# A change to a kernel

A Trainium2 kernel in raw Bass. Each change is traced through the code before it is run; then its result is given, and at the end why.

## The inputs

From the reference program:

~~~python
kernel_name = 'mk_pixart_seq_d2_seqx_r4_1ea5ff'
~~~

The reference program's inputs, by name, type and shape:

~~~text
x: float32 [4, 512, 256]
cond_1024: float32 [4, 256]
ctx_768: float32 [4, 64, 192]
L0_xcond_n1_w: float32 [256, 512]
L0_xcond_n1_b: float32 [512]
L0_xcond_n2_w: float32 [256, 512]
L0_xcond_n2_b: float32 [512]
L0_xcond_n3_w: float32 [256, 512]
L0_xcond_n3_b: float32 [512]
L0_xcond_q1: float32 [256, 1024]
L0_xcond_k1: float32 [256, 1024]
L0_xcond_v1: float32 [256, 1024]
L0_xcond_o1_w: float32 [1024, 256]
L0_xcond_o1_b: float32 [256]
L0_xcond_q2: float32 [256, 1024]
L0_xcond_k2: float32 [192, 1024]
L0_xcond_v2: float32 [192, 1024]
L0_xcond_o2_w: float32 [1024, 256]
L0_xcond_o2_b: float32 [256]
L0_xcond_ff_w1: float32 [256, 2048]
L0_xcond_ff_b1: float32 [2048]
L0_xcond_ff_w2: float32 [1024, 256]
L0_xcond_ff_b2: float32 [256]
L1_xcond_ln1_w: float32 [256]
L1_xcond_ln1_b: float32 [256]
L1_xcond_g1_w: float32 [256, 256]
L1_xcond_g1_b: float32 [256]
L1_xcond_b1_w: float32 [256, 256]
L1_xcond_b1_b: float32 [256]
L1_xcond_ln2_w: float32 [256]
L1_xcond_ln2_b: float32 [256]
L1_xcond_g2_w: float32 [256, 256]
L1_xcond_g2_b: float32 [256]
L1_xcond_b2_w: float32 [256, 256]
L1_xcond_b2_b: float32 [256]
L1_xcond_sa_wq: float32 [256, 1024]
L1_xcond_sa_wkv: float32 [256, 2048]
L1_xcond_sa_wo: float32 [1024, 256]
L1_xcond_sa_bo: float32 [256]
L1_xcond_ca_lnc_w: float32 [192]
L1_xcond_ca_lnc_b: float32 [192]
L1_xcond_ca_wq: float32 [256, 1024]
L1_xcond_ca_wkv: float32 [192, 2048]
L1_xcond_ca_wo: float32 [1024, 256]
L1_xcond_ca_bo: float32 [256]
L1_xcond_ff_w1: float32 [256, 1024]
L1_xcond_ff_b1: float32 [1024]
L1_xcond_ff_w2: float32 [1024, 256]
L1_xcond_ff_b2: float32 [256]
~~~

## The kernel

This version passes the check below. Parts that the changes do not touch are left out, as marked.

~~~python
import concourse.bass as bass
import numpy as np
from concourse import mybir
from contextlib import ExitStack
F32 = mybir.dt.float32
F32R = mybir.dt.float32r
ALU = mybir.AluOpType
ACT = mybir.ActivationFunctionType
AX = mybir.AxisListType
B, N, D = 4, 512, 256
H, DH = 16, 64
J, DC = 64, 192
P = 128
TT = N // P
KT = D // P
HP = H // 2
CP = DC // 2
JT = N // P
TILES = 2 * TT
FT = 4 * D // P
LNS = 5
EPS = 1e-5
SCALE = DH ** -0.5
SUBLAYERS = ["self0", "cross0", "ff0", "self1", "cross1", "ff1"]
LN_OF = [0, 1, 2, 3, 3, 4]
PAIR = 2
JOBS = [(k, which) for k in range(6) for which in range(PAIR)]
SCORE_BANKS = [0, 1, 2, 3]
OUT_BANKS = [1, 2, 3, 2]
OUT_READ = {0: 0, 1: 1, 2: 4, 3: 3}
TRANSPOSE_BANKS = [4, 5]
O_BANK = 6
PROJ_BANK = 7
def build(nc, a, out):
    ctx = ExitStack()
    nc.disable_value_cache = True
    def sb(name, shape, dtype=F32):
        return ctx.enter_context(nc.sbuf_tensor(name, shape, dtype))
    def split(name, shape):
        return [sb(f"{name}_{part}", shape, F32R) for part in ("high", "low")]
    def sem(name):
        return ctx.enter_context(nc.semaphore(name))
# ... lines 43 to 87 left out
    q_stack = [sb(f"q_stack{i}", [P, 2, N], F32R) for i in range(2)]
    k_stack = [sb(f"k_stack{i}", [P, 2, N], F32R) for i in range(2)]
    k_high = [sb(f"k_high{i}", [P, N], F32R) for i in range(2)]
    v_s = [sb(f"v_s{i}", [P, JT, P]) for i in range(2)]
    o_whole = [t[:, :, :].rearrange("p j d -> p (j d)") for t in v_s]
# ... lines 93 to 96 left out
    bank = [ctx.enter_context(nc.psum_tensor(f"bank{i}", [P, 512], F32)) for i in range(8)]
# ... lines 98 to 110 left out
    def nth(k, which, b):
        return b * 6 + (2 * k - 5 * which)
    class Signals:
        pass
    sig = []
    for k, name in enumerate(SUBLAYERS):
# ... lines 117 to 126 left out
        else:
# ... lines 128 to 146 left out
            if k in (0, 3):
                s.k_proj = sem(f"{name}_k_proj")
                s.q_high = sem(f"{name}_q_high")
                s.k_high = sem(f"{name}_k_high")
                s.k_crossed = sem(f"{name}_k_crossed")
            else:
                s.shifted = sem(f"{name}_shifted")
# ... lines 154 to 162 left out
    OWN, OTHER = [slice(0, DH), slice(DH, P)], [slice(DH, P), slice(0, DH)]
    SWAP = [i ^ 1 for i in range(32)]
    block = ctx.enter_context(nc.Block())
    CONSTS = [(ident, "ident"), (cond_t, "cond_t"), (ada_w, "ada_w"), (ada_vec, "ada_vec"),
# ... lines 167 to 169 left out
    def full(t):
        return t[tuple(slice(None) for _ in t.shape)]
    @block.sync
    def _(sp):
        def load_pair(k, slot, s):
            if k in (0, 3):
                sp.dma_start(w_qkv[slot][:, :, :, :], a[f"w_qkv{k // 3}"][s, :, :, :, :])\
                    .then_inc(sig[k].w[slot], 16)
            else:
                sp.dma_start(w_xq[slot][:, :, :], a[f"w_xq{k // 3}"][s, :, :, :])\
                    .then_inc(sig[k].w[slot], 16)
        def load_kv(k, slot, s):
            sp.dma_start(w_xkv[slot][:, :, :, :], a[f"w_xkv{k // 3}"][s, :, :, :, :])\
                .then_inc(sig[k].w_kv[slot], 16)
        def load_x(which, b):
            sp.dma_start(xs[which][:, :, :], a["x"][b, :, :].rearrange("(t p) d -> p t d", p=P))\
                .then_inc(x_arrived[which], 16)
# ... lines 187 to 196 left out
        def load_w_out(k):
            sp.dma_start(w_out[:, :, :], a[f"w_out{k}"]).then_inc(w_out_in, 16)
        load_w_out(0)
        sp.dma_start(w_ff[2][:, :, :], a["w_ff0"]).then_inc(w_ff_in, 16)
        for first_b in range(0, B, PAIR):
            for k, which in JOBS:
                b = first_b + which
                if k in (0, 1, 3, 4):
# ... lines 205 to 213 left out
                    nxt = k if which == 0 else (k + 3) % 6
                    if not (k >= 3 and b == B - 1):
                        for u in range(2):
                            sp.wait_ge(used, (b * HP + HP - 1 + u) * each)
                            load_pair(nxt, u, u)
                            if cross:
                                sp.wait_ge(sig[k].v_proj, b * HP + HP - 1 + u)
                                load_kv(nxt, u, u)
                if which == 0 and not (k == 5 and b + PAIR > B - 1):
                    sp.wait_ge(w_out_split, (first_b // PAIR * 6 + k + 1) * 8)
                    load_w_out((k + 1) % 6)
                if (k, which) == (3, 0):
                    sp.wait_ge(sig[2].up, (first_b + PAIR) * FT)
                    sp.dma_start(w_ff[5], a["w_ff1"]).then_inc(w_ff_in, 16)
                if (k, which) == (0, 0) and first_b:
                    sp.wait_ge(sig[5].up, first_b * FT)
                    sp.dma_start(w_ff[2][:, :, :], a["w_ff0"]).then_inc(w_ff_in, 16)
# ... lines 231 to 239 left out
    def _(pool):
# ... lines 241 to 254 left out
        def norm_std(k, which, b):
            pool.wait_ge(row_stats, nth(k, which, b) * 8 + 8)
            pool.tensor_tensor(rstd[:, :, :], mv[:, :, 1:2], eps[:, :, :], ALU.add)\
                .then_inc(row_rstd, 1)
            pool.wait_ge(row_rstd, nth(k, which, b) * 2 + 1)
            pool.tensor_tensor(rstd[:, :, :], rstd[:, :, :], half[:, :, :], ALU.pow)\
                .then_inc(row_rstd, 1)
        def add_bias(k, which, b):
            x = xs[which]
            pool.wait_ge(normed, nth(k, which, b) * TT + TT)
            for t in range(TT):
                pool.tensor_tensor(x[:, t, :], x[:, t, :], out_bias[:, k, :], ALU.add)\
                    .then_inc(biased, 1)
        def round_to(high, raw):
            nothing = zero[:, 0:1]
            if len(raw.shape) == 3:
                nothing = nothing.unsqueeze(2)
            return pool.tensor_tensor(high, raw, nothing.to_broadcast(list(raw.shape)), ALU.add)
        def split_pair(k, g, par, second, fresh=False):
# ... lines 274 to 287 left out
        def split_w_out(k, pp, c):
            pool.wait_ge(w_out_in, pp * 96 + (k + 1) * 16)
            if k:
                pool.wait_ge(out_proj_done, nth(k, 0, pp * PAIR) * TT)
            tiles = slice(c * 2, c * 2 + 2) if isinstance(c, int) else bass.ds(c * 2, 2)
            raw, *part = (t[:, tiles, :] for t in (w_out, *w_out_parts))
            round_to(part[0], raw).then_inc(w_out_split, 1)
            pool.wait_ge(w_out_split, pp * 48 + c * 2 + (8 * k + 1))
            pool.tensor_tensor(part[1], raw, part[0], ALU.subtract).then_inc(w_out_split, 1)
        def rotate(k, par, n, g):
            s = sig[k]
            pool.wait_ge(s.q_rot if n == 0 else s.k_rot, g * 2 + 2)
            at = 2 * (n if k == 3 else par)
            pool.tensor_tensor(rot[:, at + 1, :], rot[:, at + 1, :], rope_sin[:, :], ALU.mult)\
                .then_inc(s.pool, 1)
            pool.wait_ge(s.pool, g * 2 + (1 + n) if k == 3 else g + 1)
            dst = rot[:, 2 * n, :] if k == 3 else q_t[par][:, :]
            done = s.q if k == 4 else s.q_sum if n == 0 else s.k_sum
            pool.tensor_tensor(dst, rot[:, at, :], rot[:, at + 1, :], ALU.add).then_inc(done, 1)
        def rotate_pair(k, g, par):
            if k in (3, 4):
                rotate(k, par, 0, g)
            if k == 3:
                rotate(k, par, 1, g)
        def low_of_inner(s, m, g, tmp):
            pool.tensor_tensor(inner_parts[1][:, m, :], tmp, inner_parts[0][:, m, :], ALU.subtract)\
                .then_inc(s.inner, 1)
        def o_low(k, sx, g, par):
            pool.wait_ge(sig[k].o_high, g * 2 + 2)
            low_of_inner(sig[k], sx, g, o_whole[par])
        def first_splits(nxt, which_pair):
            if nxt and nxt[0] % 3 != 2:
                k, which, b = nxt
                if not which_pair:
                    split_pair(k, b * HP, 0, False, which == 0)
                else:
                    split_pair(k, b * HP + 1, 1, True, which == 0)
        def self_attention(job, nxt, pp):
            k, which, b = job
            g = b * HP
            rotate_pair(k, g + 1, 1)
            split_pair(k, g + 2, 0, False)
            if nxt:
                norm_std(*nxt)
            rotate_pair(k, g + 2, 0)
            split_pair(k, g + 3, 1, True)
            with pool.Fori(0, 2) as i:
                for u in range(2):
                    rotate_pair(k, b * HP + i * 2 + (u + 3), 1 - u)
                    split_pair(k, b * HP + i * 2 + (u + 4), u, u == 1)
                    if which == 0:
                        split_w_out(k, pp, i * 2 + u)
            rotate_pair(k, g + 7, 1)
            first_splits(nxt, 0)
            first_splits(nxt, 1)
            if nxt:
                add_bias(*nxt)
# ... lines 345 to 368 left out
        def feed_forward(job, nxt, pp):
            k, which, b = job
            if nxt:
                norm_std(*nxt)
            if which == 0:
                for c in range(4):
                    split_w_out(k, pp, c)
            first_splits(nxt, 0)
            first_splits(nxt, 1)
            if nxt:
                add_bias(*nxt)
# ... lines 380 to 393 left out
    def over_pairs(eng, b, body, end):
        body(0, b * HP, 0, True, False)
        with eng.Fori(0, 3) as i:
            body(i * 2 + 1, b * HP + i * 2 + 1, 1, False, False)
            body(i * 2 + 2, b * HP + i * 2 + 2, 0, False, False)
        body(HP - 1, b * HP + (HP - 1), 1, False, True)
        end(b * HP + HP)
    def over_cross_pairs(eng, b, body, end):
        body(0, b * HP, 0, True, False, True)
        with eng.Fori(0, 2) as i:
            for u in range(2):
                body(i * 2 + (u + 1), b * HP + i * 2 + (u + 1), 1 - u, False, False, True)
        body(5, b * HP + 5, 1, False, False, True)
        body(6, b * HP + 6, 0, False, False, False)
        body(7, b * HP + 7, 1, False, True, False)
        end(b * HP + HP)
    def over_jobs(eng, begin, start, run, finish):
        with eng.Fori(0, B // PAIR) as pp:
            jobs = [(k, which, pp * PAIR + which) for k, which in JOBS]
            begin(*jobs[0])
            start(*jobs[0])
            for n, job in enumerate(jobs):
                nxt = jobs[n + 1] if n + 1 < len(jobs) else None
                run(job, nxt, jobs[n - 1] if n else None)
                if nxt:
                    start(*nxt)
                finish(*job)
    @block.tensor
    def _(pe):
        mm = pe.matmul
        PRODUCTS = ((0, 0), (0, 1), (1, 0))
        def mm_parts(to, terms):
            n = len(terms) * len(PRODUCTS)
            for i, (lhs, rhs) in enumerate(terms):
                for j, (x, y) in enumerate(PRODUCTS):
                    at = i * len(PRODUCTS) + j
                    ins = mm(to, lhs[x], rhs[y], start=(at == 0), stop=(at == n - 1))
            return ins
# ... lines 432 to 444 left out
        def norm_turn(k, which, b, c):
            for t in range(TT):
                if c == 0:
                    pe.wait_ge(normed, nth(k, which, b) * TT + (t + 1))
                ins = pe.transpose(bank[TRANSPOSE_BANKS[c]][:, t * P:t * P + P],
                                   xn[:, t, c * P:c * P + P], ident[:, :])
            ins.then_inc(turned, 1)
        def h_ready(k, b):
            if k % 3 == 2:
                pe.wait_ge(sig[k].h0, b + 1)
                pe.wait_ge(sig[k].h1, b + 1)
            else:
                pe.wait_ge(sig[k].h1, b * 4 + 4)
        def out_free(prev, banks):
            if prev:
                tiles = max(OUT_READ[i] for i in banks)
                if tiles:
                    pe.wait_ge(x_updated, nth(*prev) * TT + tiles)
        def out_proj(k, which, b):
            s = sig[k]
            pe.wait_ge(w_out_split, (b - which) * 24 + (8 * k + 8))
            pe.wait_ge(s.inner, b * HP + (HP if k % 3 != 1 else HP + 2))
            for t in range(TT):
                if t == 3:
                    pe.wait_ge(x_updated, nth(k, which, b) * TT + 2)
                tokens = slice(t * P, t * P + P)
                mm_parts(bank[OUT_BANKS[t]][:, 0:D],
                         [([x[:, kt, tokens] for x in inner_parts], [w[:, kt, :] for w in w_out_parts])
                          for kt in range(HP)]).then_inc(out_proj_done, 1)
        def project(s, par, n, h, to, done):
            mm_parts(bank[to][:, :], [([w[:, n, kt, :] for w in w_qk_parts[par]],
                                       [x[:, kt, :] for x in h]) for kt in range(KT)])\
                .then_inc(done, 1)
        def project_v(s, par, to=PROJ_BANK):
            for t in range(JT):
                for kt in range(KT):
                    ins = mm(bank[to][:, t * P:t * P + P], h_t[:, kt, t * P:t * P + P],
                             w_qkv[par][:, 2, kt, :], start=(kt == 0), stop=(kt == KT - 1))
            ins.then_inc(s.v_proj, 1)
        def self_start(k, which, b):
            s, h = sig[k], h_parts
            h_ready(k, b)
            pe.wait_ge(s.w_split, b * (2 * HP) + 2)
            project(s, 0, 0, h, PROJ_BANK, s.q_proj)
            project(s, 0, 1, h, TRANSPOSE_BANKS[0], s.k_proj)
            project_v(s, 0, TRANSPOSE_BANKS[1])
        def self_attention(job, nxt, prev):
            k, which, b = job
            s, h = sig[k], h_parts
            def read(done, rotated, g):
                if k == 3:
                    pe.wait_ge(rotated, g * 2 + 2)
                else:
                    pe.wait_ge(done, g + 1)
            def score(t, g, par, first):
                h, it = divmod(t, TT)
                if not (first and t < 4):
                    pe.wait_ge(s.exp, g * TILES + (t - 3))
                else:
                    out_free(prev, [SCORE_BANKS[t]])
                to, q = bank[SCORE_BANKS[t % 4]][:, :], q_stack[par][:, h, it * P:it * P + P]
                mm(to, q_stack[par][OWN[h], h, it * P:it * P + P], k_high[par][OWN[h], :],
                   start=True, stop=False)
                mm(to, q, k_stack[par][:, h, :], start=False, stop=True).then_inc(s.scores, 1)
            def turn(t, g, first):
                pe.wait_ge(s.probs, g * TILES + (t + 1))
                if not (first and t < 2):
                    pe.wait_ge(s.probs_t, g * TILES + (t - 1))
                elif t == 1:
                    pe.wait_ge(s.v, g + 1)
                for jt in range(JT):
                    ins = pe.transpose(bank[TRANSPOSE_BANKS[t % 2]][:, jt * P:jt * P + P],
                                       probs[:, t % 4, jt * P:jt * P + P], ident[:, :])
                ins.then_inc(s.probs_turned, 1)
            def weigh(g, par):
                pe.wait_ge(s.probs_t, g * TILES)
                pe.wait_ge(s.v, g)
                for jt in range(JT):
                    for h in range(2):
                        ins = mm(bank[O_BANK][DH * h:DH * h + DH, :],
                                 v_s[par][:, jt, DH * h:DH * h + DH], probs_t[:, h, jt, :],
                                 start=(jt == 0), stop=(jt == JT - 1))
                ins.then_inc(s.o, 1)
            def body(sx, g, par, first, last):
                pe.wait_ge(s.q, g + 1)
                pe.wait_ge(s.k, g + 1)
                pe.wait_ge(s.k_crossed, g + 1)
                for t in range(4):
                    score(t, g, par, first)
                if not last:
                    pe.wait_ge(s.w_split, g * 2 + 4)
                    pe.wait_ge(s.v, g + 1)
                    project(s, 1 - par, 0, h, PROJ_BANK, s.q_proj)
                if not first:
                    weigh(g, 1 - par)
                for t in range(TILES):
                    turn(t, g, first)
                    if t == 1 and not last:
                        if not first:
                            pe.wait_ge(s.inner, g)
                        project(s, 1 - par, 1, h, O_BANK, s.k_proj)
                    if t + 4 < TILES:
                        score(t + 4, g, par, first)
                    if last:
                        continue
                    if t == 4:
                        read(s.q, s.q_rot if k == 3 else None, g + 1)
                        project_v(s, 1 - par)
            def end(g):
                if nxt:
                    for c in range(KT):
                        pe.wait_ge(s.probs_t, g * TILES - 1 + c)
                        norm_turn(*nxt, c)
                weigh(g, 1)
            over_pairs(pe, b, body, end)
        def front_q(k, which, g, par, to=PROJ_BANK, first=False):
            s, h = sig[k], h_parts
            pe.wait_ge(s.w_split, g * 2 + 2)
            if not first:
                pe.wait_ge(s.q_rot if k == 4 else s.q, g * 2 if k == 4 else g)
            mm_parts(bank[to][:, :], [([w[:, kt, :] for w in w_xq_parts[par]],
                                       [x[:, kt, :] for x in h]) for kt in range(KT)])\
                .then_inc(s.q_proj, 1)
        def front_kv(k, which, g, par, second, first=False):
            s, c = sig[k], k // 3
            pe.wait_ge(s.w_kv[par], g * 8 + (8 if second else 16))
            if not first:
                pe.wait_ge(s.v, g)
                pe.wait_ge(s.k, g)
            for kt in range(2):
                mm(bank[0][:, 0:J], w_xkv[par][:, 0, kt, :], ctx_b[which][:, c, kt, :],
                   start=(kt == 0), stop=(kt == 1))
            for h in range(2):
                for kt in range(2):
                    ins = mm(bank[0][J * h:J * h + J, J + DH * h:J + DH * h + DH],
                             ctx_b[which][:, c, kt, :], w_xkv[par][:, 1, kt, DH * h:DH * h + DH],
                             start=(kt == 0), stop=(kt == 1))
            ins.then_inc(s.v_proj, 1)
        def cross_start(k, which, b):
            h_ready(k, b)
            front_q(k, which, b * HP, 0, first=True)
            front_kv(k, which, b * HP, 0, False, first=True)
            front_q(k, which, b * HP + 1, 1, TRANSPOSE_BANKS[0], first=True)
        def cross_attention(job, nxt, prev):
            k, which, b = job
            s = sig[k]
            def score(g, par):
                pe.wait_ge(s.q, g + 1)
                pe.wait_ge(s.k, g + 1)
                for it in range(TT):
                    ins = mm(bank[1 + par][:, it * P:it * P + P], q_t[par][:, it * P:it * P + P],
                             k_diag[par][:, :], start=True, stop=True)
                ins.then_inc(s.scores, 1)
            def turn(g, par):
                pe.wait_ge(s.probs, g + 1)
                for it in range(TT):
                    ins = pe.transpose(bank[TRANSPOSE_BANKS[par]][:, it * P:it * P + P],
                                       probs[:, 2 * par, it * P:it * P + P], ident[:, :])
                ins.then_inc(s.probs_turned, 1)
            def weigh(g, par):
                pe.wait_ge(s.probs_t, g + 1)
                pe.wait_ge(s.v, g + 1)
                mm(bank[O_BANK][:, :], v_diag[par][:, :], probs_t[:, par, 0, :],
                   start=True, stop=True).then_inc(s.o, 1)
            def body(sx, g, par, first, last, ahead):
                if first:
                    out_free(prev, [1])
                score(g, par)
                if not first:
                    turn(g - 1, 1 - par)
                if first:
                    out_free(prev, [2])
                if not last:
                    front_kv(k, which, g + 1, 1 - par, not par)
                if ahead:
                    front_q(k, which, g + 2, par)
                if not first:
                    weigh(g - 1, 1 - par)
            def end(g):
                turn(g - 1, 1)
                if nxt:
                    norm_turn(*nxt, 0)
                    pe.wait_ge(s.probs_t, g)
                    norm_turn(*nxt, 1)
                weigh(g - 1, 1)
            over_cross_pairs(pe, b, body, end)
        def feed_forward(job, nxt, prev):
            k, which, b = job
            s = sig[k]
            free = s.gated if k == 2 else s.gelu
            pe.wait_ge(w_ff_in, (b - which) * 16 + (16 if k == 2 else 32))
            for m in range(FT):
                banks = [m % 2, 3 - m % 2]
                if m < 2:
                    out_free(prev, banks if k == 2 or m == 1 else banks[:1])
                else:
                    pe.wait_ge(free, b * FT + (m - 1))
                halves = (m, FT + m) if k == 2 else (m,)
                for to, col in zip(banks, halves):
                    for kt in range(KT):
                        ins = mm(bank[to][:, :], w_ff[k][:, kt, col * P:col * P + P],
                                 h_t[:, kt, :], start=(kt == 0), stop=(kt == KT - 1))
                ins.then_inc(s.up, 1)
            if nxt:
                for c in range(KT):
                    norm_turn(*nxt, c)
        def begin(k, which, b):
            for c in range(KT):
                norm_turn(k, which, b, c)
        setup()
        over_jobs(pe, begin,
                  lambda k, which, b: (self_start, cross_start, lambda *_: h_ready(k, b))[k % 3]
                  (k, which, b),
                  lambda job, nxt, prev: (self_attention, cross_attention, feed_forward)[job[0] % 3]
                  (job, nxt, prev), out_proj)
    @block.scalar
    def _(act):
        def h_out(k, which, b):
            s = sig[k]
            act.wait_ge(turned, nth(k, which, b) * KT + 1)
            act.activation(h_t[:, 0, :], bank[TRANSPOSE_BANKS[0]][:, :], ACT.Identity,
                           bias=coef_b[which][:, LN_OF[k], 1, 0:1],
                           scale=coef_b[which][:, LN_OF[k], 0, 0:1]).then_inc(s.h0, 1)
            if k % 3 != 2:
                act.wait_ge(s.h0, b * 2 + 1)
                act.activation(h_parts[0][:, 0, :], h_t[:, 0, :], ACT.Copy).then_inc(s.h0, 1)
        def q_high(k, g, par, n, src):
            s = sig[k]
            if k == 3:
                act.wait_ge(s.q_sum if n == 0 else s.k_sum, g + 1)
                src = rot[:, 2 * n, :]
            else:
                act.wait_ge(s.q_proj if n == 0 else s.k_proj, g + 1)
                src = bank[src][:, :]
            if n == 0:
                for h in range(2):
                    ins = act.activation(q_stack[par][OWN[h], h, :], src[OWN[h], :], ACT.Copy,
                                         scale=SCALE)
                ins.then_inc(s.q_high, 1)
            else:
                act.activation(k_high[par][:, :], src, ACT.Copy).then_inc(s.k_high, 1)
                if k == 3:
                    for h in range(2):
                        ins = act.activation(k_stack[par][OTHER[h], h, :], src[OWN[h], :], ACT.Copy)
                    ins.then_inc(s.k_crossed, 1)
        def v_out(k, g, par, src=PROJ_BANK):
            act.wait_ge(sig[k].v_proj, g + 1)
            act.activation(v_s[par][:, :, :], bank[src][:, :], ACT.Copy).then_inc(sig[k].v, 1)
        def self_start(k, which, b):
            q_high(k, b * HP, 0, 0, PROJ_BANK)
            q_high(k, b * HP, 0, 1, TRANSPOSE_BANKS[0])
            v_out(k, b * HP, 0, TRANSPOSE_BANKS[1])
        def self_attention(job, nxt):
            k, which, b = job
            s = sig[k]
            def exp(t, g):
                act.wait_ge(s.neg_max, g * TILES + (t + 1))
                act.activation(probs[:, t % 4, :], bank[SCORE_BANKS[t % 4]][:, :], ACT.Exp,
                               bias=neg_max[:, t:t + 1], scale=1.0, accum_out=sums[:, t:t + 1])\
                    .then_inc(s.exp, 1)
            def turned_out(t, g):
                h, it = divmod(t, TT)
                act.wait_ge(s.probs_turned, g * TILES + (t + 1))
                act.activation(probs_t[:, h, :, it * P:it * P + P],
                               bank[TRANSPOSE_BANKS[t % 2]][:, :].rearrange("p (j i) -> p j i", j=JT),
                               ACT.Copy).then_inc(s.probs_t, 1)
            def o_high(sx, g):
                act.wait_ge(s.o, g)
                act.activation(inner_parts[0][:, sx, :], bank[O_BANK][:, :], ACT.Copy)\
                    .then_inc(s.o_high, 1)
            def body(sx, g, par, first, last):
                for t in range(4):
                    exp(t, g)
                if k == 0 and not last:
                    q_high(k, g + 1, 1 - par, 0, PROJ_BANK)
                if not first:
                    o_high(sx - 1, g)
                for t in range(TILES):
                    turned_out(t, g)
                    if t == 0:
                        exp(4, g)
                    if not last:
                        if k == 3 and t == 1:
                            q_high(k, g + 1, 1 - par, 0, PROJ_BANK)
                        if t == (1 if k == 0 else 4):
                            q_high(k, g + 1, 1 - par, 1, O_BANK)
                        if t == 6:
                            v_out(k, g + 1, 1 - par)
                    if 2 <= t <= 4:
                        exp(t + 3, g)
            def end(g):
                if nxt:
                    h_out(*nxt)
                o_high(HP - 1, g)
            over_pairs(act, b, body, end)
        def q_out(k, g, par, src=PROJ_BANK):
            if k == 1:
                act.wait_ge(sig[k].q_proj, g + 1)
                act.activation(q_t[par][:, :], bank[src][:, :], ACT.Copy).then_inc(sig[k].q, 1)
        def ctx_v_out(k, g, par):
            act.wait_ge(sig[k].v_proj, g + 1)
            act.wait_ge(sig[k].k, g + 1)
            for h in range(2):
                r = slice(J * h, J * h + J)
                ins = act.activation(v_diag[par][r, DH * h:DH * h + DH],
                                     bank[0][r, J + DH * h:J + DH * h + DH], ACT.Copy)
            ins.then_inc(sig[k].v, 1)
        def cross_start(k, which, b):
            q_out(k, b * HP, 0)
            ctx_v_out(k, b * HP, 0)
            q_out(k, b * HP + 1, 1, TRANSPOSE_BANKS[0])
        def cross_attention(job, nxt):
            k, which, b = job
            s = sig[k]
            def turned_out(g, par):
                act.wait_ge(s.probs_turned, g + 1)
                act.activation(probs_t[:, par, 0, :], bank[TRANSPOSE_BANKS[par]][:, :], ACT.Copy)\
                    .then_inc(s.probs_t, 1)
            def o_out(sx, g, par):
                act.wait_ge(s.inner, g)
                act.wait_ge(s.o, g)
                act.activation(o_whole[par], bank[O_BANK][:, :], ACT.Copy).then_inc(s.o_high, 1)
            def o_high(sx, g, par):
                act.wait_ge(s.o_high, g * 2 - 1)
                act.activation(inner_parts[0][:, sx, :], o_whole[par], ACT.Copy)\
                    .then_inc(s.o_high, 1)
            def body(sx, g, par, first, last, ahead):
                if not first:
                    turned_out(g - 1, 1 - par)
                act.wait_ge(s.shifted, g + 1)
                act.activation(probs[:, 2 * par, :], probs[:, 2 * par + 1, :], ACT.Exp, scale=SCALE)\
                    .then_inc(s.exp, 1)
                if ahead:
                    q_out(k, g + 2, par)
                if not first:
                    o_out(sx - 1, g, 1 - par)
                if not last:
                    ctx_v_out(k, g + 1, 1 - par)
                if not first:
                    o_high(sx - 1, g, 1 - par)
            def end(g):
                turned_out(g - 1, 1)
                if nxt:
                    h_out(*nxt)
                o_out(HP - 1, g, 1)
                o_high(HP - 1, g, 1)
            over_cross_pairs(act, b, body, end)
        def feed_forward(job, nxt):
            k, which, b = job
            s = sig[k]
            for m in range(FT):
                act.wait_ge(s.up, b * FT + (m + 1))
                if k == 2:
                    if m >= 2:
                        act.wait_ge(s.gated, b * FT + (m - 1))
                    src, bias = bank[3 - m % 2], ff_bias[:, FT + m:FT + m + 1]
                else:
                    if m >= 2:
                        act.wait_ge(s.inner, b * FT + (m - 1))
                    src, bias = bank[m % 2], ff_bias[:, 2 * FT + m:2 * FT + m + 1]
                dst = hidden[:, m % 2, :]
                act.activation(dst, src[:, :], ACT.Gelu, bias=bias, scale=1.0).then_inc(s.gelu, 1)
            if nxt:
                h_out(*nxt)
        def begin(k, which, b):
            act.wait_ge(batch_ready, b * 2 + 4)
            h_out(k, which, b)
        over_jobs(act, begin,
                  lambda k, which, b: (self_start, cross_start, lambda *_: None)[k % 3](k, which, b),
                  lambda job, nxt, prev: (self_attention, cross_attention, feed_forward)[job[0] % 3]
                  (job, nxt), lambda *_: None)
    @block.vector
    def _(dve):
        def setup():
            dve.wait_ge(consts_in, 16 * (len(CONSTS) + 1))
            for b in range(B):
                dve.bn_stats(ctx_stats[:, b, :], ctx_rows[:, b, :]).then_inc(setup_dve, 1)
            dve.wait_ge(setup_dve, B)
            for b in range(B):
                dve.bn_aggr(ctx_mv[:, b, :], ctx_stats[:, b, :]).then_inc(setup_dve, 1)
            dve.wait_ge(setup_dve, 2 * B)
            dve.wait_ge(setup_pool, 9)
            for b in range(B):
                dve.tensor_scalar(ctx_norm[:, b, :], ctx_rows[:, b, :], ctx_mv[:, b, 0:1],
                                  ctx_rstd[:, b, :], ALU.subtract, ALU.mult).then_inc(setup_dve, 1)
            dve.wait_ge(setup_pe, 1)
            emb = bank[0][:, 0:10 * KT * B].rearrange("p (m b) -> p m b", b=B)
            for n in range(3):
                for c in range(KT):
                    v = 4 * n + c
                    dve.tensor_scalar(coef[:, :, n, 0, c], emb[:, v, :], ada_vec[:, v:v + 1], 1.0,
                                      ALU.add, ALU.add)
                    ins = dve.tensor_scalar(coef[:, :, n, 1, c], emb[:, v + 2, :],
                                            ada_vec[:, v + 2:v + 3], None, ALU.add)
            for n in range(2):
                for c in range(KT):
                    m = 12 + 4 * n + c
                    dve.tensor_scalar(ada_tmp[:, 2 * n, c, :], emb[:, m, :], vec(n, c, 0), 1.0,
                                      ALU.add, ALU.add).then_inc(setup_dve, 1)
                    dve.tensor_scalar(ada_tmp[:, 2 * n + 1, c, :], emb[:, m + 2, :], vec(n, c, 1),
                                      None, ALU.add).then_inc(setup_dve, 1)
            dve.wait_ge(setup_dve, 3 * B + 8)
            for n in range(2):
                for c in range(KT):
                    dve.tensor_scalar(coef[:, :, 3 + n, 0, c], ada_tmp[:, 2 * n, c, :], vec(n, c, 2),
                                      None, ALU.mult).then_inc(setup_dve, 1)
                    dve.scalar_tensor_tensor(out=coef[:, :, 3 + n, 1, c],
                                             in0=ada_tmp[:, 2 * n, c, :], scalar=vec(n, c, 3),
                                             in1=ada_tmp[:, 2 * n + 1, c, :], op0=ALU.mult,
                                             op1=ALU.add).then_inc(setup_dve, 1)
            dve.wait_ge(setup_pe, 2)
            turned = bank[1][0:CP, :].rearrange("p (b c j) -> p b c j", b=B, c=2)
            for c in range(2):
                dve.tensor_scalar(ctx_all[:, 1, :, c, :], turned[:, :, c, :], ctx_vec[:, 0, c:c + 1],
                                  ctx_vec[:, 1, c:c + 1], ALU.mult, ALU.add).then_inc(setup_dve, 1)
            dve.wait_ge(setup_dve, 3 * B + 18)
        def vec(n, c, i):
            at = 12 + (n * 4 + i) * KT + c
            return ada_vec[:, at:at + 1]
        def norm_stats(k, which, b):
            s, x = sig[k], xs[which]
            if k == 0:
                dve.wait_ge(x_arrived[which], (b + (2 - which)) * 8)
            else:
                dve.wait_ge(x_updated, nth(k - 1, which, b) * TT + TT)
            for t in range(TT):
                dve.bn_stats(stats[:, t, :], x[:, t, :]).then_inc(row_stats, 1)
            dve.wait_ge(row_stats, nth(k, which, b) * 8 + 4)
            dve.tensor_tensor(totals[:, :, :], stats[:, :, 1:3], stats[:, :, 4:6], ALU.add)\
                .then_inc(row_stats, 1)
            dve.tensor_tensor(apart[:, :, :], stats[:, :, 1:2], stats[:, :, 4:5], ALU.subtract)\
                .then_inc(row_stats, 1)
            dve.wait_ge(row_stats, nth(k, which, b) * 8 + 6)
            dve.tensor_scalar(mv[:, :, 0:1], totals[:, :, 0:1], 0.5, None, ALU.mult)
            dve.scalar_tensor_tensor(out=apart[:, :, :], in0=apart[:, :, :], scalar=0.25,
                                     in1=apart[:, :, :], op0=ALU.mult, op1=ALU.mult)\
                .then_inc(row_stats, 1)
            dve.wait_ge(row_stats, nth(k, which, b) * 8 + 7)
            dve.scalar_tensor_tensor(out=mv[:, :, 1:2], in0=totals[:, :, 1:2], scalar=1.0 / D,
                                     in1=apart[:, :, :], op0=ALU.mult, op1=ALU.add)\
                .then_inc(row_stats, 1)
        def norm_apply(k, which, b):
            s, x = sig[k], xs[which]
            dve.wait_ge(row_rstd, nth(k, which, b) * 2 + 2)
            for t in range(TT):
                dve.tensor_scalar(xn[:, t, :], x[:, t, :], mv[:, t, 0:1], rstd[:, t, :],
                                  ALU.subtract, ALU.mult).then_inc(normed, 1)
        def h_out(k, which, b):
            s = sig[k]
            dve.wait_ge(turned, nth(k, which, b) * KT + 2)
            dve.tensor_scalar(h_t[:, 1, :], bank[TRANSPOSE_BANKS[1]][:, :],
                              coef_b[which][:, LN_OF[k], 0, 1:2],
                              coef_b[which][:, LN_OF[k], 1, 1:2], ALU.mult, ALU.add)\
                .then_inc(s.h1, 1)
            if k % 3 != 2:
                high, low = h_parts
                dve.wait_ge(s.h1, b * 4 + 1)
                dve.tensor_copy(high[:, 1, :], h_t[:, 1, :]).then_inc(s.h1, 1)
                dve.wait_ge(s.h1, b * 4 + 2)
                dve.tensor_tensor(low[:, 1, :], h_t[:, 1, :], high[:, 1, :], ALU.subtract)\
                    .then_inc(s.h1, 1)
                dve.wait_ge(s.h0, b * 2 + 2)
                dve.tensor_tensor(low[:, 0, :], h_t[:, 0, :], high[:, 0, :], ALU.subtract)\
                    .then_inc(s.h1, 1)
        def residual(k, which, b):
            s, x = sig[k], xs[which]
            dve.wait_ge(biased, nth(k, which, b) * TT + TT)
            for t in range(TT):
                dve.wait_ge(out_proj_done, nth(k, which, b) * TT + (t + 1))
                dve.tensor_tensor(x[:, t, :], bank[OUT_BANKS[t]][:, 0:D], x[:, t, :], ALU.add)\
                    .then_inc(x_updated, 1)
        def rope(k, n, g, src=PROJ_BANK):
            s = sig[k]
            parts = s.q_rot if n == 0 else s.k_rot
            dve.wait_ge(s.q_proj if n == 0 else s.k_proj, g + 1)
            dve.tensor_tensor(rot[:, 2 * n, :], bank[src][:, :], rope_cos[:, :], ALU.mult)\
                .then_inc(parts, 1)
            dve.stream_shuffle(rot[:, 2 * n + 1, :], bank[src][:, :], SWAP).then_inc(parts, 1)
        def q_low(k, g, par, n, src=PROJ_BANK):
            s = sig[k]
            dve.wait_ge(s.q_high if n == 0 else s.k_high, g + 1)
            whole = rot[:, 2 * n, :] if k == 3 else bank[src][:, :]
            for h in range(2):
                own, other = OWN[h], OTHER[h]
                if n == 0:
                    ins = dve.scalar_tensor_tensor(
                        out=q_stack[par][other, h, :], in0=whole[own, :], scalar=SCALE,
                        in1=q_stack[par][own, h, :], op0=ALU.mult, op1=ALU.subtract)
                else:
                    ins = dve.tensor_tensor(k_stack[par][own, h, :], whole[own, :],
                                            k_high[par][own, :], ALU.subtract)
            ins.then_inc(s.q if n == 0 else s.k, 1)
            if k == 0 and n == 1:
                for h in range(2):
                    ins = dve.tensor_copy(k_stack[par][OTHER[h], h, :], k_high[par][OWN[h], :])
                ins.then_inc(s.k_crossed, 1)
        def self_start(k, which, b):
            for n, src in ((0, PROJ_BANK), (1, TRANSPOSE_BANKS[0])):
                if k == 3:
                    rope(k, n, b * HP, src)
                else:
                    q_low(k, b * HP, 0, n, src)
            if k == 3:
                q_low(k, b * HP, 0, 0)
                q_low(k, b * HP, 0, 1)
        def self_attention(job, nxt):
            k, which, b = job
            s = sig[k]
            def row_max(t, g):
                dve.wait_ge(s.scores, g * TILES + (t + 1))
                dve.tensor_reduce(neg_max[:, t:t + 1], bank[SCORE_BANKS[t % 4]][:, :], AX.X,
                                  ALU.max, negate=True).then_inc(s.neg_max, 1)
            def normalise(t, g):
                dve.wait_ge(s.exp, g * TILES + (t + 1))
                dve.reciprocal(recips[:, t:t + 1], sums[:, t:t + 1]).then_inc(s.recip, 1)
                dve.wait_ge(s.recip, g * TILES + (t + 1))
                dve.tensor_scalar(probs[:, t % 4, :], probs[:, t % 4, :], recips[:, t:t + 1], None,
                                  ALU.mult).then_inc(s.probs, 1)
            def o_out(sx, g):
                dve.wait_ge(s.o_high, g)
                dve.tensor_tensor(inner_parts[1][:, sx, :], bank[O_BANK][:, :],
                                  inner_parts[0][:, sx, :], ALU.subtract).then_inc(s.inner, 1)
            def body(sx, g, par, first, last):
                for t in range(3):
                    row_max(t, g)
                normalise(0, g)
                row_max(3, g)
                normalise(1, g)
                if k == 3 and not last:
                    rope(k, 0, g + 1)
                normalise(2, g)
                normalise(3, g)
                if k == 0 and not last:
                    q_low(k, g + 1, 1 - par, 0)
                if last and nxt:
                    norm_apply(*nxt)
                if not first:
                    o_out(sx - 1, g)
                row_max(4, g)
                if first and nxt:
                    norm_stats(*nxt)
                if k == 3 and not last:
                    rope(k, 1, g + 1, O_BANK)
                row_max(5, g)
                normalise(4, g)
                if k == 0 and not last:
                    q_low(k, g + 1, 1 - par, 1, O_BANK)
                row_max(6, g)
                normalise(5, g)
                row_max(7, g)
                if k == 3 and not last:
                    q_low(k, g + 1, 1 - par, 0)
                normalise(6, g)
                normalise(7, g)
                if k == 3 and not last:
                    q_low(k, g + 1, 1 - par, 1)
            def end(g):
                if nxt:
                    h_out(*nxt)
                o_out(HP - 1, g)
            over_pairs(dve, b, body, end)
        def cross_q_out(k, g, par, src=PROJ_BANK):
            if k == 4:
                s = sig[k]
                dve.wait_ge(s.q_proj, g + 1)
                dve.tensor_tensor(rot[:, 2 * par, :], bank[src][:, :], rope_cos[:, :],
                                  ALU.mult).then_inc(s.q_rot, 1)
                dve.stream_shuffle(rot[:, 2 * par + 1, :], bank[src][:, :], SWAP)\
                    .then_inc(s.q_rot, 1)
        def ctx_k_out(k, g, par):
            s = sig[k]
            dve.wait_ge(s.v_proj, g + 1)
            src = bank[0][:, 0:J]
            if k == 4:
                dve.tensor_tensor(rot_k[:, 0, :], src, rope_cos[:, 0:J], ALU.mult)\
                    .then_inc(s.k_rot, 1)
                dve.stream_shuffle(rot_k[:, 1, :], src, SWAP).then_inc(s.k_rot, 1)
                dve.wait_ge(s.k_rot, g * 3 + 2)
                dve.tensor_tensor(rot_k[:, 1, :], rot_k[:, 1, :], rope_sin[:, 0:J], ALU.mult)\
                    .then_inc(s.k_rot, 1)
                dve.wait_ge(s.k_rot, g * 3 + 3)
            for h in range(2):
                r = slice(DH * h, DH * h + DH)
                c = slice(J * h, J * h + J)
                if k == 4:
                    ins = dve.tensor_tensor(k_diag[par][r, c], rot_k[r, 0, :], rot_k[r, 1, :],
                                            ALU.add)
                else:
                    ins = dve.tensor_copy(k_diag[par][r, c], bank[0][r, 0:J])
            ins.then_inc(s.k, 1)
        def cross_start(k, which, b):
            cross_q_out(k, b * HP, 0)
            ctx_k_out(k, b * HP, 0)
            cross_q_out(k, b * HP + 1, 1, TRANSPOSE_BANKS[0])
        def cross_attention(job, nxt):
            k, which, b = job
            s = sig[k]
            rows = 2 * TT
            def by_row(ap):
                return ap.rearrange("p (r j) -> p r j", j=J)
            def across(ap):
                return ap.unsqueeze(2).to_broadcast([P, rows, J])
            def softmax_a(g, par):
                dve.wait_ge(s.scores, g + 1)
                dve.tensor_reduce(neg_max[:, :], by_row(bank[1 + par][:, :]), AX.X, ALU.max,
                                  negate=True).then_inc(s.neg_max, 1)
                dve.wait_ge(s.neg_max, g + 1)
                dve.tensor_tensor(by_row(probs[:, 2 * par + 1, :]), by_row(bank[1 + par][:, :]),
                                  across(neg_max[:, :]), ALU.add).then_inc(s.shifted, 1)
            def softmax_b(g, par):
                dve.wait_ge(s.exp, g + 1)
                dve.tensor_reduce(sums[:, :], by_row(probs[:, 2 * par, :]), AX.X, ALU.add)\
                    .then_inc(s.sums, 1)
                dve.wait_ge(s.sums, g + 1)
                dve.reciprocal(recips[:, :], sums[:, :]).then_inc(s.recip, 1)
                dve.wait_ge(s.recip, g + 1)
                dve.tensor_tensor(by_row(probs[:, 2 * par, :]), by_row(probs[:, 2 * par, :]),
                                  across(recips[:, :]), ALU.mult).then_inc(s.probs, 1)
            def body(sx, g, par, first, last, ahead):
                softmax_a(g, par)
                if last and nxt:
                    norm_apply(*nxt)
                if not last:
                    ctx_k_out(k, g + 1, 1 - par)
                softmax_b(g, par)
                if ahead:
                    cross_q_out(k, g + 2, par)
                if first and nxt:
                    norm_stats(*nxt)
            over_cross_pairs(dve, b, body, lambda g: h_out(*nxt) if nxt else None)
        def feed_forward(job, nxt):
            k, which, b = job
            s = sig[k]
            if nxt:
                norm_stats(*nxt)
            for m in range(FT):
                tmp = hidden[:, m % 2, :]
                dve.wait_ge(s.gelu, b * FT + (m + 1))
                if k == 2:
                    tmp = hidden_gated[:, m % 2, :]
                    dve.scalar_tensor_tensor(out=tmp, in0=bank[m % 2][:, :],
                                             scalar=ff_bias[:, m:m + 1], in1=hidden[:, m % 2, :],
                                             op0=ALU.add, op1=ALU.mult).then_inc(s.gated, 1)
                    dve.wait_ge(s.gated, b * FT + (m + 1))
                high, low = (t[:, m, :] for t in inner_parts)
                dve.tensor_copy(high, tmp).then_inc(s.high, 1)
                dve.wait_ge(s.high, b * FT + (m + 1))
                dve.tensor_tensor(low, tmp, high, ALU.subtract).then_inc(s.inner, 1)
                if m == 3 and nxt:
                    norm_apply(*nxt)
            if nxt:
                h_out(*nxt)
        setup()
        def begin(k, which, b):
            for i in range(PAIR):
                dve.tensor_copy(coef_b[i][:, :, :, :], coef[:, b + i, :, :, :])\
                    .then_inc(batch_ready, 1)
                dve.tensor_copy(ctx_b[i][:, :, :, :], ctx_all[:, :, b + i, :, :])\
                    .then_inc(batch_ready, 1)
            dve.wait_ge(batch_ready, b * 2 + 4)
            norm_stats(k, which, b)
            norm_apply(k, which, b)
            h_out(k, which, b)
        over_jobs(dve, begin,
                  lambda k, which, b: (self_start, cross_start, lambda *_: None)[k % 3](k, which, b),
                  lambda job, nxt, prev: (self_attention, cross_attention, feed_forward)[job[0] % 3]
                  (job, nxt), residual)
    ctx.close()
def kernel(**inputs):
    import concourse.bacc as bacc
    from concourse.bass_utils import run_bass_kernel_spmd
    g = {n: np.asarray(v) for n, v in inputs.items()}
    l0 = {n[9:]: v for n, v in g.items() if n.startswith("L0_xcond_")}
    l1 = {n[9:]: v for n, v in g.items() if n.startswith("L1_xcond_")}
    def by_partition(w, p=P):
        return w.reshape(-1, p, w.shape[1]).transpose(1, 0, 2)
    def columns(v, p=P):
        return v.reshape(-1, p).T
    def per_pair(w, p=P):
        t = w.shape[0] // p
        return w.reshape(t, p, HP, P).transpose(2, 1, 0, 3)
    inner = H * DH
    arrays = {
        "x": g["x"],
        "cond_t": by_partition(g["cond_1024"].T),
        "ctx_rows": g["ctx_768"].transpose(1, 0, 2),
        "ctx_t": g["ctx_768"].reshape(B, J, 2, CP).transpose(3, 0, 2, 1),
        "ident": np.eye(P, dtype=np.float32),
        "ada_w": by_partition(np.concatenate(
            [l0["n1_w"], l0["n2_w"], l0["n3_w"], l1["g1_w"], l1["b1_w"], l1["g2_w"], l1["b2_w"]], 1)),
        "ada_vec": np.concatenate([columns(v) for v in (
            l0["n1_b"], l0["n2_b"], l0["n3_b"], l1["g1_b"], l1["b1_b"], l1["ln1_w"], l1["ln1_b"],
            l1["g2_b"], l1["b2_b"], l1["ln2_w"], l1["ln2_b"])], 1),
        "ctx_vec": np.stack([columns(l1["ca_lnc_w"], CP), columns(l1["ca_lnc_b"], CP)], 1),
        "out_bias": np.broadcast_to(np.stack(
            [l0["o1_b"], l0["o2_b"], l0["ff_b2"], l1["sa_bo"], l1["ca_bo"], l1["ff_b2"]]), (P, 6, D)),
        "ff_bias": np.concatenate([columns(l0["ff_b1"]), columns(l1["ff_b1"])], 1),
        "w_ff0": by_partition(l0["ff_w1"]),
        "w_ff1": by_partition(l1["ff_w1"]),
    }
    for k, w in enumerate((l0["o1_w"], l0["o2_w"], l0["ff_w2"], l1["sa_wo"], l1["ca_wo"],
                           l1["ff_w2"])):
        arrays[f"w_out{k}"] = by_partition(w)
    qkv = [(l0["q1"], l0["k1"], l0["v1"]),
           (l1["sa_wq"], l1["sa_wkv"][:, :inner], l1["sa_wkv"][:, inner:])]
    cross = [(l0["q2"], l0["k2"], l0["v2"]),
# ... lines 1151 to 1158 left out
    cos, sin = (np.tile(np.repeat(f(angle), 2, 1).T, (2, 1)) for f in (np.cos, np.sin))
    sign = np.tile(np.array([-1.0, 1.0], np.float32), P // 2)[:, None]
# ... lines 1161 to 1163 left out
    aps = {n: nc.dram_tensor(n + "_dram", v.shape, F32, kind="ExternalInput").ap()
           for n, v in arrays.items()}
    out = nc.dram_tensor("out_dram", (B, N, D), F32, kind="ExternalOutput").ap()
# ... lines 1167 to 1170 left out
~~~

## The check

Each version is built for the chip and then run in the instruction-level simulator with its race detector on. The run must end, and the outputs must be finite and agree with the reference within bounds. A version can fail by a data race, a semaphore race, a deadlock, NaN or inf, wrong values, a read of memory that it has not written, or a refusal by the build. The simulator fills memory that was never written with NaN and refuses most reads of bytes that still belong to an earlier tile.

## Change 1, to the kernel above

~~~diff
--- before.py
+++ after.py
@@ -683,10 +683,11 @@
                 ins.then_inc(s.q_high, 1)
             else:
                 act.activation(k_high[par][:, :], src, ACT.Copy).then_inc(s.k_high, 1)
-                if k == 3:
-                    for h in range(2):
-                        ins = act.activation(k_stack[par][OTHER[h], h, :], src[OWN[h], :], ACT.Copy)
-                    ins.then_inc(s.k_crossed, 1)
+        def k_cross(k, g, par):
+            act.wait_ge(sig[k].k_high, g + 1)
+            for h in range(2):
+                ins = act.activation(k_stack[par][OTHER[h], h, :], k_high[par][OWN[h], :], ACT.Copy)
+            ins.then_inc(sig[k].k_crossed, 1)
         def v_out(k, g, par, src=PROJ_BANK):
             act.wait_ge(sig[k].v_proj, g + 1)
             act.activation(v_s[par][:, :, :], bank[src][:, :], ACT.Copy).then_inc(sig[k].v, 1)
@@ -694,6 +695,7 @@
             q_high(k, b * HP, 0, 0, PROJ_BANK)
             q_high(k, b * HP, 0, 1, TRANSPOSE_BANKS[0])
             v_out(k, b * HP, 0, TRANSPOSE_BANKS[1])
+            k_cross(k, b * HP, 0)
         def self_attention(job, nxt):
             k, which, b = job
             s = sig[k]
@@ -726,8 +728,10 @@
                     if not last:
                         if k == 3 and t == 1:
                             q_high(k, g + 1, 1 - par, 0, PROJ_BANK)
-                        if t == (1 if k == 0 else 4):
+                        if t == (2 if k == 0 else 4):
                             q_high(k, g + 1, 1 - par, 1, O_BANK)
+                        if t == 5:
+                            k_cross(k, g + 1, 1 - par)
                         if t == 6:
                             v_out(k, g + 1, 1 - par)
                     if 2 <= t <= 4:
@@ -934,10 +938,6 @@
                     ins = dve.tensor_tensor(k_stack[par][own, h, :], whole[own, :],
                                             k_high[par][own, :], ALU.subtract)
             ins.then_inc(s.q if n == 0 else s.k, 1)
-            if k == 0 and n == 1:
-                for h in range(2):
-                    ins = dve.tensor_copy(k_stack[par][OTHER[h], h, :], k_high[par][OWN[h], :])
-                ins.then_inc(s.k_crossed, 1)
         def self_start(k, which, b):
             for n, src in ((0, PROJ_BANK), (1, TRANSPOSE_BANKS[0])):
                 if k == 3:
@@ -987,11 +987,11 @@
                     rope(k, 1, g + 1, O_BANK)
                 row_max(5, g)
                 normalise(4, g)
-                if k == 0 and not last:
-                    q_low(k, g + 1, 1 - par, 1, O_BANK)
                 row_max(6, g)
                 normalise(5, g)
                 row_max(7, g)
+                if k == 0 and not last:
+                    q_low(k, g + 1, 1 - par, 1, O_BANK)
                 if k == 3 and not last:
                     q_low(k, g + 1, 1 - par, 0)
                 normalise(6, g)
~~~

### Trace

1. The hunks, in order.
- Hunk 1 (ACT): the k == 3 crossed copy leaves `q_high`. A new `k_cross` waits on `k_high >= g + 1`, copies `k_high[par][OWN[h], :]` into `k_stack[par][OTHER[h], h, :]`, and increments `k_crossed`.
- Hunk 2 (ACT `self_start`): `k_cross(k, b * HP, 0)` is added after `v_out`.
- Hunk 3 (ACT body): for k == 0, `q_high(..., 1, O_BANK)` moves from t == 1 to t == 2. `k_cross(k, g + 1, 1 - par)` is added at t == 5.
- Hunk 4 (DVE `q_low`): the k == 0 crossed copy and its `k_crossed` increment are removed. No wait goes with them.
- Hunk 5 (DVE body): for k == 0, `q_low(k, g + 1, 1 - par, 1, O_BANK)` moves behind `row_max(7, g)`. It reads bank 6 and `k_high`, writes `k_stack`, and increments `s.k`.

2. Counts of `k_crossed`. HP = 8. For b = 0, `self_start` gives 1, and bodies g = 0..6 give 2..8; body 7 is `last` and gives none. PE waits `k_crossed >= g + 1`, that is 1 at g = 0, 5 at g = 4 and 8 at g = 7. For b = 1 the start gives 9 and PE waits for 9. Each increment comes from ACT, once per pair, for both k = 0 and k = 3, so only one increment can meet each wait.

3. Legality and values. An ACT Copy reading the float32r `k_high`-like tiles is new as a source, but source and destination are both F32R SBUF tiles and the engine is ScalarE. The partition shift, from 0:64 to 64:128 and back, is the same as in the removed ACT copy from `src[OWN[h], :]`. The value is the rounded high part of k, and a second rounding leaves it unchanged. For k == 3 the old code rounded `rot` on writing, which gives the same number. No printed line shows a refusal.

4. Read of `k_high[par]` by `k_cross`. The writer is ACT's `activation(k_high[par][:, :], src, ACT.Copy).then_inc(s.k_high, 1)`. The reader waits `k_high >= g + 1` on the same engine. In body g the writer runs at t == 2 (k = 0) or t == 4 (k = 3) and brings the count to g + 2. `k_cross(g + 1)` at t == 5 waits for g + 2. In `self_start` the count is b·8 + 1 on both sides. The semaphore closes the same-engine read.

5. Overwrite of `k_high[par]` two pairs later. `k_cross(g + 1)` increments `k_crossed` to g + 2. PE waits for that at the head of body g + 1 and later issues `project(..., s.k_proj)`. For k = 0, ACT's `q_high(g + 3)` waits on a later `k_proj`. For k = 3 it waits on `k_sum`, which follows `k_rot`, which follows `k_proj`. DVE's read of `k_high` is covered the same way by `pe.wait_ge(s.k, g + 1)`.

6. Overwrite of `k_stack[1 - par]` halves. The last readers are PE's scores of pair g − 1, all eight. Those are followed by `scores`, `neg_max` and ACT's `exp(7, g - 1)`, which waits before any ACT instruction of body g. In `self_start` the previous self-attention job lies behind the `q_proj` wait. ACT writes the `OTHER[h]` partitions of slot h and DVE writes the `own` partitions, so the two are disjoint.

7. Does bank 6 see ACT and DVE together for k = 0? `q_low` waits `k_high >= g + 2`, which fires when ACT's bank read completes. Then DVE reads the bank. The two are serial.

8. Can PE's `weigh` overwrite bank 6 before the later DVE read? `weigh(g + 1, ...)` sits in body g + 1, after `pe.wait_ge(s.k, g + 1)` with value g + 2. That increment is on the last `q_low` instruction. For the last pair, body 6 reads k of pair 7, and body 7 waits `s.k >= 8` before its `weigh`. The k projection into bank 6 in body g + 1 comes later still. The write into bank 6 in body g waits `s.inner >= g`, unchanged. Closed by the `s.k` wait.

9. Deadlock, k = 0, body g = 0.
- ACT order: exp 0–3, q_high(q), turned_out 0, exp 4, turned_out 1, turned_out 2, q_high(k), exp 5, turned_out 3, exp 6, turned_out 4, exp 7, turned_out 5, k_cross, turned_out 6, v_out, turned_out 7.
- PE order: turn 0, score 4, turn 1, project k, score 5, turn 2, score 6, turn 3, score 7, turn 4, project_v, turn 5, turn 6, turn 7.
- DVE order: normalise 0–3, q_low(q), row_max 4, norm_stats, row_max 5, normalise 4, row_max 6, normalise 5, row_max 7, q_low(k), normalise 6, normalise 7.
- q_high(k) needs `k_proj`, issued after turn 1. Turn 2 needs `probs >= 3` and `probs_t >= 1`, both met early.
- exp 5 needs row_max 5, which needs score 5, which needs `exp >= 2`. Met.
- row_max 6 needs score 6, after turn 2. normalise 5 needs exp 5, behind q_high(k), which is unblocked.
- row_max 7 needs score 7, after turn 3 (`probs >= 4`, `probs_t >= 2`). Met.
- q_low(k) needs `k_high >= 2`, given before exp 5.
- exp 7 needs row_max 7, which precedes q_low(k). turn 6 needs normalise 6, which follows q_low(k).
- project_v waits `s.q >= 2`, from q_low(q) earlier in the body.
No cycle forms. In g = 4 the added `s.inner >= 4` wait is met by `o_out`, which precedes row_max 4 on DVE. In g = 7 none of the moved lines run.

10. Deadlock, k = 3. `k_cross` at t == 5 waits only on ACT's own increment from t == 4, so it adds no cross-engine edge. PE needs `k_crossed` only at the next body's head, and ACT reaches t == 5 from PE's turn 5 in the current body. In `self_start`, `k_cross` follows `v_out`, whose `v_proj` comes from PE's `self_start`, ahead of the `k_crossed` wait.

11. Does dropping the `rot[:, 2, :]` read from ACT, or the DVE copy, lose an ordering? DVE's next `rope` write of `rot[:, 2, :]` waits on `k_proj`, issued after PE's wait for `s.k` and `k_crossed`. Both follow ACT's `k_high` completion. PROJ_BANK traffic is untouched. `split_pair` and the Pool's `cross_attention` are partly left out; their printed lines name neither `k_crossed` nor `k_stack`.

12. Weighing. The counts match, no wait cycle appears, and every moved access has a semaphore chain. The riskiest new accesses are the late DVE read of bank 6, closed by `pe.wait_ge(s.k, g + 1)`, and ACT's read of `k_high`, closed by `act.wait_ge(sig[k].k_high, g + 1)`. The residual doubt is a build rule on a float32r source for an ACT Copy, on which the Trainium skill does not say. The version is expected to pass.

Verdict before the run: it passes the check (chance of passing: 88 in 100).

### Result

The version passed the check.

## Why change 1 passed

A near version failed with a data race:

~~~text
PsumBankConflict: PSUM bank conflict (core 0): DVE READ(bank4) and the earlier Activation READ(bank4) both use PSUM bank 4, partitions 0-31, and nothing orders them: the earlier instruction is Activation instruction #6 and engine DVE is only synchronized with Activation instructions through #5.
Prior Instruction I-19013 : ACT Activation out=[dt.float32r@k_stack0_set+65536:[[1024, 64], [1, 512]]] in=[dt.float32@bank4_set:[[512, 64], [1, 512]], 0, 1, 0] func=ActivationFunctionType.Copy 
[cut]
~~~

From that version to this one:

~~~diff
--- before.py
+++ after.py
@@ -684,7 +684,9 @@
             else:
                 act.activation(k_high[par][:, :], src, ACT.Copy).then_inc(s.k_high, 1)
-                for h in range(2):
-                    ins = act.activation(k_stack[par][OTHER[h], h, :], src[OWN[h], :], ACT.Copy)
-                ins.then_inc(s.k_crossed, 1)
+        def k_cross(k, g, par):
+            act.wait_ge(sig[k].k_high, g + 1)
+            for h in range(2):
+                ins = act.activation(k_stack[par][OTHER[h], h, :], k_high[par][OWN[h], :], ACT.Copy)
+            ins.then_inc(sig[k].k_crossed, 1)
         def v_out(k, g, par, src=PROJ_BANK):
             act.wait_ge(sig[k].v_proj, g + 1)
@@ -694,4 +696,5 @@
             q_high(k, b * HP, 0, 1, TRANSPOSE_BANKS[0])
             v_out(k, b * HP, 0, TRANSPOSE_BANKS[1])
+            k_cross(k, b * HP, 0)
         def self_attention(job, nxt):
             k, which, b = job
@@ -726,6 +729,8 @@
                         if k == 3 and t == 1:
                             q_high(k, g + 1, 1 - par, 0, PROJ_BANK)
-                        if t == 4:
+                        if t == (2 if k == 0 else 4):
                             q_high(k, g + 1, 1 - par, 1, O_BANK)
+                        if t == 5:
+                            k_cross(k, g + 1, 1 - par)
                         if t == 6:
                             v_out(k, g + 1, 1 - par)
~~~

The weak spot is the PSUM bank holding the k projection for k == 0: bank 4 in `self_start`, bank 6 in the body. ACT and DVE both read it, and DVE's `q_low` waits only on `s.k_high`. The Trainium skill, "PSUM — Partial Sum Buffer", states that two engines on one bank × quadrant collide even when both only read; the message applies the same rule.

The near version kept `act.activation(k_stack[par][OTHER[h], h, :], src[OWN[h], :], ACT.Copy)` behind the `k_high` increment, with `src` the bank. Counting ACT's printed instructions from 1: two in `h_out`, two q copies, the `k_high` copy (#5), then the first crossed copy (#6). I-19013 fits: it reads bank4 and writes `k_stack0` at 65536 = 64 × 1024, partition 64. DVE, synchronized through #5, is likely in `q_low`'s subtraction. In the original kernel these lines stood under `if k == 3`, where `src` is `rot` in SBUF.

Here `k_cross` reads `k_high[par][OWN[h], :]` in SBUF, so the copy that increments `k_high` is ACT's last read of that projection, and DVE's wait covers it. `act.wait_ge(sig[k].k_high, g + 1)` orders the same-engine read. `pe.wait_ge(s.k, g + 1)` keeps `weigh` off bank 6 until the delayed `q_low` is done. On the chip: not run.

The trace in hindsight. Steps 7 and 8 decided it, with step 4. Step 7 examined bank 6 and left out bank 4 in `self_start`, where the near version failed; the same `k_high` wait closes it. Step 8 is false for first bodies: "The write into bank 6 in body g waits `s.inner >= g`". That wait sits under `if not first`, so g = 0, 8, 16, 24 skip it; there the previous job's `out_proj` wait on `s.inner` comes earlier on PE, except for the very first job, which has no previous job and before which no printed line uses bank 6. Step 11 calls `split_pair` and the Pool's `cross_attention` partly left out, which understates it: of the first only the `def` line is printed and of the second nothing, so its check of their printed lines shows nothing. The result settles step 12's doubt: the build accepts a float32r source for an ACT Copy.

To carry over. When a copy moves to another engine and its source is a PSUM bank that a second engine also reads, check that what the second engine waits on covers the first engine's last read of that bank (for example an increment on that read or on a later compute instruction of that engine, or one that another engine gives after waiting for it), in the prologue as well as in the loop body.
